# A change to a kernel

A Trainium2 kernel in Tile for eight cores. Each change is traced through the code before it is run; then its result is given, and at the end why.

## The inputs

From the reference program:

~~~python
kernel_name = 'mk_seq_postln_d1_jaxref_r8_d602ba'
_drawn_inputs = setup_float32
def setup_float32(seed: int=0):
    np.random.seed(seed)
    _w = jnp.asarray
    def _L0_attn_setup():
        import jax, jax.numpy as jnp
        import numpy as np
        DIM = 128
        N_HEADS = 16
        B, T = (2, 256)
        key = jax.random.key(0)
        ks = jax.random.split(key, 9)
        s = 1.0 / np.sqrt(DIM)
        return {'x': jax.random.normal(ks[0], (B, T, DIM), dtype=jnp.float32), 'Wq': jax.random.normal(ks[1], (DIM, DIM), dtype=jnp.float32) * s, 'bq': jnp.zeros((DIM,), dtype=jnp.float32), 'Wk': jax.random.normal(ks[2], (DIM, DIM), dtype=jnp.float32) * s, 'bk': jnp.zeros((DIM,), dtype=jnp.float32), 'Wv': jax.random.normal(ks[3], (DIM, DIM), dtype=jnp.float32) * s, 'bv': jnp.zeros((DIM,), dtype=jnp.float32), 'Wo': jax.random.normal(ks[4], (DIM, DIM), dtype=jnp.float32) * s, 'bo': jnp.zeros((DIM,), dtype=jnp.float32)}
    _L0_attn_in = _L0_attn_setup()
    def _L0_ffn_setup():
        import jax, jax.numpy as jnp
        import numpy as np
        B, S, D, E, F = (2, 128, 128, 14, 256)
        key = jax.random.key(0)
        k0, k1, k2, k3 = jax.random.split(key, 4)
        h = jax.random.normal(k0, (B, S, D), jnp.float32)
        gate_w = jax.random.normal(k1, (E, D), jnp.float32) * 0.02
        w1 = jax.random.normal(k2, (E, D, F), jnp.float32) * (1.0 / np.sqrt(D).astype(np.float32))
        b1 = jnp.zeros((E, F), jnp.float32)
        w2 = jax.random.normal(k3, (E, F, D), jnp.float32) * (1.0 / np.sqrt(F).astype(np.float32))
        b2 = jnp.zeros((E, D), jnp.float32)
        return {'h': h, 'gate_w': gate_w, 'w1': w1, 'b1': b1, 'w2': w2, 'b2': b2}
    _L0_ffn_in = _L0_ffn_setup()
    _d = {'L0_attn_x': _L0_attn_in['x'], 'L0_attn_Wq': _L0_attn_in['Wq'], 'L0_attn_bq': _L0_attn_in['bq'], 'L0_attn_Wk': _L0_attn_in['Wk'], 'L0_attn_bk': _L0_attn_in['bk'], 'L0_attn_Wv': _L0_attn_in['Wv'], 'L0_attn_bv': _L0_attn_in['bv'], 'L0_attn_Wo': _L0_attn_in['Wo'], 'L0_attn_bo': _L0_attn_in['bo'], 'L0_ffn_gate_w': _L0_ffn_in['gate_w'], 'L0_ffn_w1': _L0_ffn_in['w1'], 'L0_ffn_b1': _L0_ffn_in['b1'], 'L0_ffn_w2': _L0_ffn_in['w2'], 'L0_ffn_b2': _L0_ffn_in['b2']}
    _x0 = _d['L0_attn_x']
    _d['L0_attn_x'] = jax.random.normal(jax.random.fold_in(jax.random.key(0), 1), (8, 512, 128), dtype=_x0.dtype)
    del _x0
    return _d
def setup_float32(seed=0):
    import zlib
    import numpy as np
    out = dict(_drawn_inputs(seed))
    spreads = {'L0_attn_bq': (0.0, 0.63),
     'L0_attn_bk': (0.0, 0.8),
     'L0_attn_bv': (0.0, 0.1),
     'L0_attn_bo': (0.0, 0.1),
     'L0_ffn_b1': (0.0, 0.348),
     'L0_ffn_b2': (0.0, 0.1)}
    factors = {}
    for name, (base, spread) in spreads.items():
        noise = np.random.default_rng([zlib.crc32(name.encode()), seed]).standard_normal(out[name].shape)
        drawn = base * np.exp(spread * noise) if base else spread * noise
        out[name] = jnp.asarray(drawn.astype(out[name].dtype))
    for name, factor in factors.items():
        out[name] = (out[name] * factor).astype(out[name].dtype)
    return out
def setup_inputs():
    return {k: jnp.asarray(v).astype(jnp.bfloat16) for k, v in setup_float32(0).items()}
~~~

## The kernel

This version passes the check below.

~~~python
import math
import concourse.bass as bass
import concourse.tile as tile
import concourse.replica_groups as rg
from concourse import mybir
F32 = mybir.dt.float32
BF = mybir.dt.bfloat16
U32 = mybir.dt.uint32
I32 = mybir.dt.int32
ALU = mybir.AluOpType
ACTF = mybir.ActivationFunctionType
AX = mybir.AxisListType
PSUM = bass.MemoryType.PSUM
ENG = mybir.EngineType
D = 128
T = 512
H = 16
E = 14
F = 256
CQ = 20.0
CK = 8.5
SAFE = 1.0e31
SCALE = 1.0 / math.sqrt(float(D))
EPS = 1e-5
def input_shard_spec():
    return {"L0_attn_x": (("core_a", "core_b", "hbm"), None, None)}
def kernel(tc, ins, outs):
    nc = tc.nc
    out = outs[0]
    x_d = ins["L0_attn_x"]
    with (
        tc.tile_pool(name="const", bufs=1) as cp,
        tc.tile_pool(name="work", bufs=2) as wp,
        tc.tile_pool(name="pt", bufs=6) as ppool,
        tc.tile_pool(name="big", bufs=2, space=PSUM) as big,
        tc.tile_pool(name="small", bufs=2, space=PSUM) as small,
        tc.tile_pool(name="accp", bufs=2, space=PSUM) as accp,
        tc.tile_pool(name="dp", bufs=3, space=bass.MemoryType.DRAM) as dp,
        tc.tile_pool(name="hgp", bufs=7) as hgp,
    ):
        def c(shape, dt, name):
            return cp.tile(shape, dt, name=name)
        xq = c([128, 4, D], BF, "xq")
        wn = c([128, 4, D], BF, "wn")
        brow = c([128, 2, D], BF, "brow")
        xn = c([128, 4, D], BF, "xn")
        gn = c([128, D], BF, "gn")
        b2n = c([128, D], BF, "b2n")
        w1 = c([128, E, F], BF, "w1")
        w1l = c([128, E, F], BF, "w1l")
        w2 = c([128, E, 2, D], BF, "w2")
        bpad = c([128, 2, 2, 8, 16], BF, "bpad")
        wz = c([128, 512], BF, "wz")
        onesq = c([128, 128], BF, "onesq")
        warm = c([1, 2], F32, "warm")
        ident = c([128, 128], BF, "ident")
        wqp = c([128, 2, 2, 8, 16], BF, "wqp")
        hmask = c([128, 8, 128], BF, "hmask")
        va = c([128, 4, H, 9], BF, "va")
        mhalf = c([128, 1], F32, "mhalf")
        econ = c([128, 1], F32, "econ")
        epsc = c([128, 1], F32, "epsc")
        iota = c([128, E], F32, "iota")
        kT = c([128, 2, T], BF, "kT")
        qT = c([128, 2, T], BF, "qT")
        Qm = c([128, 4, H, 128], BF, "Qm")
        xT = c([128, 4, 128], BF, "xT")
        xTf = xT[:].rearrange("p b t -> p (b t)")
        wT = c([128, 2, 128], BF, "wT")
        gT = c([128, E], BF, "gT")
        bqk = c([128, 2], F32, "bqk")
        x1T = c([128, 2, 4, 128], BF, "x1T")
        x1 = c([128, 4, 128], F32, "x1")
        hl = c([128, 2, 4, 128], BF, "hl")
        wTt = c([128, 4, 128], BF, "wTt")
        web = c([128, 2, 128], BF, "web")
        wb = c([128, 3, E, 128], BF, "wb")
        wb3 = c([128, E, 128], BF, "wb3")
        good = c([1, 1], F32, "good")
        chk = c([128, 4, H], F32, "chk")
        ind = c([128, 2, 2, 1024], BF, "ind")
        goods = c([1, 8, 1], F32, "goods")
        least = c([1, 1], I32, "least")
        def load():
            nc.vector.memset(warm[:], 0.0)
            nc.vector.memset(bpad[:], 0.0)
            nc.vector.memset(bpad[0:1, 1, :, :, 8:10], 1.0)
            nc.vector.memset(bpad[0:1, 1, :, :, 10:14], 8.0)
            nc.vector.memset(bpad[0:1, 0, :, :, 10:14], -17.75)
            nc.gpsimd.memset(wz[:], 0.0)
            nc.gpsimd.memset(gn[:], 0.0)
            nc.gpsimd.memset(b2n[:], 0.0)
            nc.vector.memset(brow[:], 0.0)
            nc.scalar.activation(warm[:, 1:2], warm[:, 0:1], ACTF.Exp)
            sy = nc.sync
            sy.dma_start(out=xq[:], in_=x_d[0].rearrange("(p b) d -> p b d", b=4))
            sy.dma_start(out=wn[:, 1], in_=ins["L0_attn_Wk"][:, :])
            sy.dma_start(out=wn[:, 0], in_=ins["L0_attn_Wq"][:, :])
            for t, nm in enumerate(("L0_attn_bq", "L0_attn_bk")):
                sy.dma_start(out=bpad[0:1, t].rearrange("o g h i -> o (g h) i")[:, :, 0:8],
                             in_=ins[nm][:].rearrange("(o a i) -> o a i", o=1, i=8))
            sy.dma_start(out=wn[:, 2], in_=ins["L0_attn_Wv"][:, :])
            sy.dma_start(out=wn[:, 3], in_=ins["L0_attn_Wo"][:, :])
            sy.dma_start(out=brow[0:1, 0], in_=ins["L0_attn_bv"][:].unsqueeze(0))
            sy.dma_start(out=gn[0:E], in_=ins["L0_ffn_gate_w"][:, :])
            sy.dma_start(out=brow[0:1, 1], in_=ins["L0_attn_bo"][:].unsqueeze(0))
            for sp in range(2):
                sy.dma_start(out=xn[sp * 64:(sp + 1) * 64],
                             in_=x_d[0].rearrange("(b a s) d -> s a b d", b=4, s=2)[sp])
            sy.dma_start(
                out=w1l[:],
                in_=ins["L0_ffn_w1"][:, D - 1, :].unsqueeze(0).to_broadcast([128, E, F]),
            )
            sy.dma_start(out=w1[0:127], in_=ins["L0_ffn_w1"][:, 0:127, :].rearrange("e d f -> d e f"))
            sy.dma_start(out=w1[127:128], in_=ins["L0_ffn_b1"][:, :].unsqueeze(0))
            sy.dma_start(out=b2n[0:E], in_=ins["L0_ffn_b2"][:, :])
            sy.dma_start(out=w2[:], in_=ins["L0_ffn_w2"][:, :, :].rearrange("e (f h) d -> f e h d", h=2))
            nc.gpsimd.memset(ident[:], 0.0)
            nc.gpsimd.affine_select(
                out=ident[:], in_=ident[:], pattern=[[-1, 128]], compare_op=ALU.not_equal,
                fill=1.0, base=0, channel_multiplier=1)
            nc.vector.memset(wqp[:], 0.0)
            nc.vector.memset(onesq[:], 1.0)
            nc.vector.memset(hmask[:], 1.0)
            nc.gpsimd.affine_select(
                out=hmask[:], in_=hmask[:], pattern=[[-16, 8], [0, 128]], compare_op=ALU.is_ge,
                fill=0.0, base=0, channel_multiplier=1)
            nc.gpsimd.affine_select(
                out=hmask[:], in_=hmask[:], pattern=[[16, 8], [0, 128]], compare_op=ALU.is_ge,
                fill=0.0, base=15, channel_multiplier=-1)
            nc.vector.memset(va[:], 1.0)
            nc.vector.memset(epsc[:], EPS)
        tiles = [(0, 0, 0), (0, 0, 1), (1, 1, 0), (1, 0, 0), (1, 1, 1), (1, 0, 1)]
        for qb in (2, 3):
            for kb in ([0, 2, 1], [0, 3, 1, 2])[qb - 2]:
                for g in range(2):
                    tiles.append((qb, kb, g))
        sc, pt, av, nav = {}, {}, {}, {}
        def S(i):
            qb, kb, g = tiles[i]
            sc[i] = big.tile([128, 2, 512], F32, tag="b", name="sc")
            for hh in range(2):
                nc.tensor.matmul(
                    sc[i][:, hh], lhsT=kT[:, g, kb * 128:(kb + 1) * 128],
                    rhs=Qm[:, qb, g * 8 + hh * 4:g * 8 + hh * 4 + 4].rearrange("p h t -> p (h t)"),
                    start=True, stop=True)
        def X(i):
            qb, kb, g = tiles[i]
            pt[i] = ppool.tile([128, 8, 128], BF, tag="pt", name="pt")
            nc.scalar.activation(pt[i][:].rearrange("p h t -> p (h t)"),
                                 sc[i][:].rearrange("p a t -> p (a t)"), ACTF.Exp, scale=SCALE)
            if kb == qb:
                pv = pt[i][:].rearrange("p h (s a) -> p h s a", s=2)
                nc.gpsimd.affine_select(
                    out=pv, in_=pv, pattern=[[0, 8], [1, 2], [2, 64]], compare_op=ALU.is_ge,
                    fill=0.0, base=0, channel_multiplier=-1)
        def A(i):
            qb, kb, g = tiles[i]
            first = qb not in av
            nav[qb] = nav.get(qb, 0) + 1
            last = nav[qb] == 2 * qb + 2
            if first:
                av[qb] = accp.tile([128, H, 9], F32, tag="a", name=f"av{qb}")
            for h in range(8):
                nc.tensor.matmul(
                    av[qb][:, g * 8 + h], lhsT=pt[i][:, h], rhs=va[:, kb, g * 8 + h],
                    start=first and h == 0, stop=last and h == 7, skip_group_check=True)
        def ln_rs(r, tag):
            st = wp.tile([128, 6], F32, tag="st", name="st")
            mv = wp.tile([128, 2], F32, tag="mv", name="mv")
            nc.vector.bn_stats(st[:], r)
            nc.vector.bn_aggr(mv[:], st[:])
            rs = wp.tile([128, 1], F32, tag="rs", name="rs")
            nc.vector.tensor_scalar(rs[:], mv[:, 1:2], EPS, None, op0=ALU.add)
            nc.gpsimd.tensor_tensor(rs[:], rs[:], mhalf[:], op=ALU.pow)
            return mv, rs
        muls = []
        def fill():
            if muls:
                mul(muls.pop(0))
        def post(b, gap=(1, 1, 4, 1, 4), a=None):
            guard = a is None
            a = av[b] if guard else a
            rc = wp.tile([128, H], F32, tag="rc", name="rc")
            nc.vector.reciprocal(rc[:], a[:, :, 8])
            if guard and b < 3:
                nc.vector.tensor_tensor(chk[:, b], a[:, :, 8], rc[:], op=ALU.max)
            an = wp.tile([128, H, 8], BF, tag="an", name="an")
            nc.vector.tensor_tensor(an[:], a[:, :, 0:8], rc[:].unsqueeze(2).to_broadcast([128, H, 8]),
                                    op=ALU.mult)
            if guard and b == 3:
                nc.vector.tensor_tensor(chk[:, b], a[:, :, 8], rc[:], op=ALU.max)
            for _ in range(gap[0]):
                yield
            pat = small.tile([128, 128], BF, tag="s", name="pat")
            nc.tensor.transpose(pat[:], an[:].rearrange("p h i -> p (h i)"), ident[:])
            aT = wp.tile([128, 128], BF, tag="aT", name="aT")
            nc.vector.tensor_copy(aT[:], pat[:])
            for _ in range(gap[1]):
                yield
            po = small.tile([128, 128], F32, tag="s", name="po")
            nc.tensor.matmul(po[:], lhsT=onesq[:], rhs=brow[:, 1], start=True, stop=False)
            nc.tensor.matmul(po[:], lhsT=aT[:], rhs=wT[:, 1], start=False, stop=True)
            r = wp.tile([128, 128], F32, tag="r", name="r")
            nc.vector.tensor_tensor(r[:], po[:], xn[:, b], op=ALU.add)
            mv, rs = ln_rs(r[:], "a")
            if guard:
                fill()
            yield
            late = nc.gpsimd if guard and b == 3 else nc.vector
            late.tensor_scalar(x1[:, b], r[:], mv[:, 0:1], rs[:], op0=ALU.subtract, op1=ALU.mult)
            nc.vector.tensor_scalar(hl[:, 0, b, 0:127], r[:, 0:127], mv[:, 0:1], rs[:],
                                    op0=ALU.subtract, op1=ALU.mult)
            late.tensor_tensor(hl[:, 1, b], x1[:, b], hl[:, 0, b], op=ALU.subtract)
            for _ in range(gap[2] - 1):
                yield
            pxt = small.tile([128, 2, 128], BF, tag="s", name="pxt")
            for s in range(2):
                nc.tensor.transpose(pxt[:, s], hl[:, s, b], ident[:])
            nc.vector.tensor_copy(x1T[:, :, b], pxt[:])
            for _ in range(gap[3]):
                yield
            pl = small.tile([128, E], F32, tag="s", name="pl")
            for s in range(2):
                nc.tensor.matmul(pl[:], lhsT=x1T[:, s, b], rhs=gT[:], start=(s == 0), stop=(s == 1))
            lgt = wp.tile([128, E], F32, tag="lg", name="lg")
            lg = lgt[:]
            nc.vector.tensor_copy(lg, pl[:])
            m8 = wp.tile([128, 8], F32, tag="m8", name="m8")
            i8 = wp.tile([128, 8], U32, tag="i8", name="i8")
            nc.vector.max(m8[:], lg)
            u = wp.tile([128, 1], F32, tag="u", name="u")
            nc.vector.tensor_tensor(u[:], m8[:, 1:2], m8[:, 0:1], op=ALU.subtract)
            nc.gpsimd.tensor_tensor(u[:], econ[:], u[:], op=ALU.pow)
            nc.vector.max_index(i8[:], m8[:], lg)
            ix = wp.tile([128, 2], F32, tag="ix", name="ix")
            nc.vector.tensor_copy(ix[:], i8[:, 0:2])
            if guard:
                fill()
            yield
            dn = wp.tile([128, 1], F32, tag="dn", name="dn")
            nc.vector.tensor_scalar(dn[:], u[:], 1.0, 1e-10, op0=ALU.add, op1=ALU.max)
            nc.vector.reciprocal(dn[:], dn[:])
            slow = guard and b == 3
            if guard and b == 2:
                fill()
            if slow:
                yield
            wt = wp.tile([128, 2, E], F32, tag="wt", name="wt")
            nc.vector.tensor_scalar(wt[:, 0], iota[:], ix[:, 1:2], u[:], op0=ALU.is_equal, op1=ALU.mult)
            if slow:
                yield
            nc.vector.scalar_tensor_tensor(out=wt[:, 1], in0=iota[:], scalar=ix[:, 0:1], in1=wt[:, 0],
                                           op0=ALU.is_equal, op1=ALU.add)
            if slow:
                yield
            nc.vector.tensor_scalar(web[:, b % 2, 0:E], wt[:, 1], dn[:], None, op0=ALU.mult)
            for _ in range(gap[4] - 1):
                yield
            pwt = small.tile([128, 128], BF, tag="s", name="pwt")
            nc.tensor.transpose(pwt[:], web[:, b % 2], ident[:])
            nc.vector.tensor_copy(wTt[:, b], pwt[:])
            if b < 3:
                wd = dp.tile([E, 128], BF, tag="wd", name="wd")
                nc.sync.dma_start(out=wd[:], in_=wTt[0:E, b])
                nc.sync.dma_start(out=wb[:, b], in_=wd[:].unsqueeze(0).to_broadcast([128, E, 128]))
            yield
        def check():
            red = wp.tile([128, 1], F32, tag="red", name="red")
            okb = wp.tile([128, 1], BF, tag="okb", name="okb")
            for t in range(2):
                for j, (lim, op) in enumerate(((CQ, ALU.is_ge), (-CQ, ALU.is_le)) if t == 0 else
                                              ((CK, ALU.is_ge), (-CK, ALU.is_le))):
                    nc.vector.tensor_scalar(ind[:, t, j], (qT, kT)[t][:].rearrange("p g n -> p (g n)"), lim, None,
                                            op0=op)
                yield
            pnw = accp.tile([128, 512], F32, tag="a", name="pn")
            pn = pnw[:, 0:1]
            nc.tensor.matmul(pnw[:], lhsT=wz[:, 0:128], rhs=wz[:], start=True, stop=True)
            yield
            for j in range(32):
                nc.tensor.matmul(pn, lhsT=ind[:, j // 16, j // 8 % 2, j % 8 * 128:j % 8 * 128 + 128],
                                 rhs=onesq[:, 0:1], start=(j == 0), stop=(j == 31))
            yield
            nc.vector.tensor_reduce(red[:], chk[:].rearrange("p b h -> p (b h)"), axis=AX.X, op=ALU.max)
            yield
            nc.vector.tensor_scalar(red[:], red[:], SAFE, None, op0=ALU.is_le)
            yield
            nc.vector.scalar_tensor_tensor(out=okb[:], in0=pn, scalar=0.5, in1=red[:],
                                           op0=ALU.is_lt, op1=ALU.mult)
            yield
            pc = small.tile([1, 1], F32, tag="s", name="pc")
            nc.tensor.matmul(pc[:], lhsT=okb[:], rhs=onesq[:, 0:1], start=True, stop=True)
            nc.vector.tensor_copy(good[:], pc[:])
            yield
        def redo():
            ctr = wp.tile([128, 128], BF, tag="ctr", name="ctr")
            cv = ctr[:].rearrange("p (s a) -> p s a", s=2)
            nc.gpsimd.memset(ctr[:], 0.0)
            nc.gpsimd.affine_select(out=cv, in_=cv, pattern=[[1, 2], [2, 64]], compare_op=ALU.is_ge,
                                    fill=-1.0e30, base=0, channel_multiplier=-1)
            L = wp.tile([128, 1024], BF, tag="L", name="L")
            nc.vector.memset(L[:], 0.0)
            for t in range(2):
                for g in range(2):
                    pq = small.tile([128, 512], F32, tag="s", name="pq")
                    nc.tensor.matmul(pq[:], lhsT=wqp[:, t, g].rearrange("p h i -> p (h i)"), rhs=xTf[:, :],
                                     start=True, stop=False, skip_group_check=True)
                    for b in range(4):
                        nc.tensor.matmul(pq[:, b * 128:b * 128 + 128],
                                         lhsT=bpad[:, t, g].rearrange("p h i -> p (h i)"), rhs=onesq[:],
                                         start=False, stop=(b == 3), skip_group_check=True)
                    if t == 1:
                        nc.vector.tensor_copy(kT[:, g], pq[:])
                        continue
                    nc.vector.tensor_copy(qT[:, g].rearrange("p (b s a) -> p b s a", s=2, a=64),
                                          pq[:].rearrange("p (b a s) -> p b s a", s=2, a=64))
                    for b in range(4):
                        nc.vector.tensor_tensor(
                            Qm[:, b, g * 8:g * 8 + 8],
                            qT[:, g, b * 128:b * 128 + 128].unsqueeze(1).to_broadcast([128, 8, 128]),
                            hmask[:], op=ALU.mult)
            for qb in range(4):
                m = wp.tile([128, H], F32, tag="m", name="m")
                w = (qb + 1) * 128
                for h in range(H):
                    sp = small.tile([128, 512], F32, tag="s", name="sp")
                    nc.tensor.matmul(sp[:, 0:w], lhsT=Qm[:, qb, h], rhs=kT[:, h // 8, 0:w],
                                     start=True, stop=False, skip_group_check=True)
                    nc.tensor.matmul(sp[:, w - 128:w], lhsT=ctr[:], rhs=ident[:],
                                     start=False, stop=True, skip_group_check=True)
                    nc.vector.tensor_reduce(m[:, h:h + 1], sp[:, 0:w], axis=AX.X, op=ALU.max)
                nc.vector.tensor_scalar(m[:], m[:], -1.0, None, op0=ALU.mult)
                for g in range(2):
                    mg = m[:, g * 8:g * 8 + 8]
                    nc.vector.tensor_copy(L[:, 8:1024:144], mg)
                    nc.vector.tensor_tensor(L[:, 9:1024:144], mg, L[:, 8:1024:144], op=ALU.subtract)
                    for hh in range(2):
                        z = small.tile([128, 4, 128], F32, tag="s", name="z")
                        for i in range(4):
                            hl_ = hh * 4 + i
                            nc.tensor.matmul(z[:, i], lhsT=L[:, hl_ * 128:hl_ * 128 + 128], rhs=ident[:],
                                             start=(i == 0), stop=(i == 3), skip_group_check=True)
                        q = Qm[:, qb, g * 8 + hh * 4:g * 8 + hh * 4 + 4]
                        nc.vector.tensor_tensor(q, q, z[:], op=ALU.add)
                ra = accp.tile([128, H, 9], F32, tag="a", name="ra")
                for kb in range(qb + 1):
                    for g in range(2):
                        p_ = ppool.tile([128, 8, 128], BF, tag="pt", name="p_")
                        for hh in range(2):
                            s_ = small.tile([128, 512], F32, tag="s", name="s_")
                            nc.tensor.matmul(
                                s_[:], lhsT=kT[:, g, kb * 128:(kb + 1) * 128],
                                rhs=Qm[:, qb, g * 8 + hh * 4:g * 8 + hh * 4 + 4].rearrange("p h t -> p (h t)"),
                                start=True, stop=True)
                            nc.scalar.activation(p_[:, hh * 4:hh * 4 + 4].rearrange("p h t -> p (h t)"), s_[:],
                                                 ACTF.Exp, scale=SCALE)
                        if kb == qb:
                            pv = p_[:].rearrange("p h (s a) -> p h s a", s=2)
                            nc.gpsimd.affine_select(
                                out=pv, in_=pv, pattern=[[0, 8], [1, 2], [2, 64]], compare_op=ALU.is_ge,
                                fill=0.0, base=0, channel_multiplier=-1)
                        for h in range(8):
                            nc.tensor.matmul(
                                ra[:, g * 8 + h], lhsT=p_[:, h], rhs=va[:, kb, g * 8 + h],
                                start=(kb == 0 and g == 0 and h == 0), stop=(kb == qb and g == 1 and h == 7),
                                skip_group_check=True)
                yield qb, ra
        with tc.manual_schedule(engines={ENG.PE, ENG.Activation, ENG.SP, ENG.Pool}):
            load()
            psx = big.tile([128, 4, 128], BF, tag="b", name="psx")
            pwarm = accp.tile([128, 512], F32, tag="a", name="pwarm")
            def dummy(w):
                nc.tensor.matmul(pwarm[:, 0:w], lhsT=wz[:, 0:128], rhs=wz[:, 0:w], start=True, stop=True)
            for _ in range(3):
                dummy(384)
            for b in range(4):
                nc.tensor.transpose(psx[:, b], xq[:, b], ident[:])
            nc.vector.tensor_copy(xT[:, 0].rearrange("p (t b) -> p b t", b=4), psx[:, :, 0:32])
            psw = {}
            for i in (1, 0):
                psw[i] = small.tile([128, 128], BF, tag="s", name="psw")
                nc.tensor.transpose(psw[i][:], wn[:, i], ident[:])
            dummy(256)
            nc.scalar.copy(wqp[:, 1, :, :, 0:8], psw[1][:].rearrange("p (g h i) -> p g h i", g=2, h=8))
            nc.vector.tensor_copy(wqp[:, 0, :, :, 0:8], psw[0][:].rearrange("p (g h i) -> p g h i", g=2, h=8))
            nc.scalar.copy(xTf[:, 128:512].rearrange("p (t b) -> p b t", b=4), psx[:, :, 32:128])
            def wrow(t, g):
                return wqp[:, t, g].rearrange("p h i -> p (h i)")
            def brw(t, g):
                return bpad[:, t, g].rearrange("p h i -> p (h i)")
            ps0 = {}
            for t in (1, 0):
                ps0[t] = accp.tile([128, 2, 128], F32, tag="a", name="ps0")
                for g in range(2):
                    nc.tensor.matmul(ps0[t][:, g], lhsT=wrow(t, g), rhs=xT[:, 0], start=(g == 0), stop=False,
                                     skip_group_check=True)
            for t in (0, 1):
                for g in range(2):
                    nc.tensor.matmul(ps0[t][:, g], lhsT=brw(t, g), rhs=onesq[:], start=False, stop=True,
                                     skip_group_check=True)
            psb = small.tile([128, 2], F32, tag="s", name="psb")
            for k in range(2):
                nc.tensor.matmul(psb[:, k:k + 1], lhsT=brw(1, k),
                                 rhs=onesq[:, 0:1], start=(k == 0), stop=(k == 1), skip_group_check=True)
            nc.scalar.copy(kT[:, :, 0:128], ps0[1][:])
            def clipk(v):
                nc.vector.tensor_scalar(v, v, CK, -CK, op0=ALU.min, op1=ALU.max)
            nc.gpsimd.memset(mhalf[:], -0.5)
            nc.gpsimd.memset(econ[:], math.e)
            nc.gpsimd.memset(web[:], 0.0)
            nc.gpsimd.memset(hl[:, 0, :, 127:128], 1.0)
            nc.gpsimd.iota(iota[:], pattern=[[1, E]], base=0, channel_multiplier=0,
                           allow_small_or_imprecise_dtypes=True)
            nc.scalar.copy(bqk[:], psb[:])
            def mask(qb, g, h0, nh):
                nc.vector.tensor_tensor(
                    Qm[:, qb, g * 8 + h0:g * 8 + h0 + nh],
                    qT[:, g, qb * 128:qb * 128 + 128].unsqueeze(1).to_broadcast([128, nh, 128]),
                    hmask[:, h0:h0 + nh], op=ALU.mult)
            psk = {}
            def proj(t, g):
                psk[t, g] = small.tile([128, 384], F32, tag="s", name="ps")
                nc.tensor.matmul(psk[t, g][:], lhsT=wrow(t, g), rhs=xTf[:, 128:512], start=True, stop=(t == 1),
                                 skip_group_check=True)
                if t == 0:
                    nc.tensor.matmul(psk[t, g][:], lhsT=brw(t, g),
                                     rhs=onesq[:].unsqueeze(1).to_broadcast([128, 3, 128]),
                                     start=False, stop=True, skip_group_check=True)
            for g in range(2):
                nc.vector.tensor_scalar(qT[:, g, 0:128].rearrange("p (s a) -> p s a", s=2),
                                        ps0[0][:, g].rearrange("p (a s) -> p s a", s=2), CQ, -CQ,
                                        op0=ALU.min, op1=ALU.max)
                mask(0, g, 0, 4)
                if g == 0:
                    clipk(kT[:, :, 0:128])
                mask(0, g, 4, 4)
            for g in range(2):
                proj(1, g)
                nc.scalar.activation(kT[:, g, 128:512], psk[1, g][:], ACTF.Identity, bias=bqk[:, g:g + 1])
            S(0)
            proj(0, 0)
            S(1)
            proj(0, 1)
            psw2 = small.tile([128, 2, 128], BF, tag="s", name="psw2")
            for i in range(2):
                nc.tensor.transpose(psw2[:, i], wn[:, 2 + i], ident[:])
            for g in range(2):
                nc.vector.tensor_scalar(qT[:, g, 128:512].rearrange("p (b s a) -> p b s a", s=2, a=64),
                                        psk[0, g][:].rearrange("p (b a s) -> p b s a", s=2, a=64), CQ, -CQ,
                                        op0=ALU.min, op1=ALU.max)
                if g == 0:
                    clipk(kT[:, :, 128:256])
                mask(1, g, 0, 4)
                mask(1, g, 4, 4)
            clipk(kT[:, :, 256:512])
            X(0)
            X(1)
            S(2)
            nc.scalar.copy(wT[:], psw2[:])
            psv = accp.tile([128, 4, 128], F32, tag="a", name="psv")
            for b in range(4):
                nc.tensor.matmul(psv[:, b], lhsT=xT[:, b], rhs=wT[:, 0], start=(b == 0), stop=False,
                                 skip_group_check=True)
                nc.tensor.matmul(psv[:, b], lhsT=onesq[:], rhs=brow[:, 0], start=False, stop=(b == 3),
                                 skip_group_check=True)
            nc.vector.tensor_copy(va[:, :, :, 0:8], psv[:].rearrange("p b (h i) -> p b h i", h=H))
            posts = []
            n = len(tiles)
            avq = []
            clip = check()
            order = [1]
            def step():
                for p in list(posts)[::order[0]]:
                    with tc.high_priority():
                        done = next(p, "end") == "end"
                    if done:
                        posts.remove(p)
            sube = [0]
            subdep = []
            def w1sub():
                e = sube[0]
                if e < E:
                    sube[0] += 1
                    t = nc.vector.tensor_tensor(w1[0:127, e], w1[0:127, e], w1l[0:127, e], op=ALU.subtract)
                    tc.add_manual_dep(
                        t.ins, subdep[0].name,
                        mybir.DependencyInfo(mybir.DependencyClass.NoSync, mybir.DependencyReason.DATA),
                        reason="order")
            def runav(i):
                for d, j in sorted(avq):
                    if d > i:
                        break
                    avq.remove((d, j))
                    A(j)
                    qb = tiles[j][0]
                    if qb == 1 and not subdep:
                        subdep.append(gtc.ins)
                    if nav[qb] == 2 * qb + 2:
                        posts.append(post(qb, ((1, 1, 4, 1, 4), (1, 2, 4, 2, 4), (2, 1, 4, 1, 7), (1, 1, 6, 2, 3))[qb]))
            NP = E // 2
            chunks = [(qb, 1, e0, min(4, E - e0)) for qb in range(4) for e0 in range(0, E, 4)]
            N2 = len(chunks)
            hp, hg, y = {}, {}, {}
            def w1m(k):
                qb, nq, e0, ne = chunks[k]
                hp[k] = big.tile([128, 1024], F32, tag="b", name="hp")
                w = nq * 128
                for i in range(2 * ne):
                    e, fh = divmod(i, 2)
                    nc.tensor.matmul(hp[k][:, i * w:(i + 1) * w], lhsT=w1[:, e0 + e, fh:F:2],
                                     rhs=x1T[:, 0, qb:qb + nq].rearrange("p b t -> p (b t)"),
                                     start=(i * w % 512 == 0), stop=True, skip_group_check=True)
            def gelu(k):
                qb, nq, e0, ne = chunks[k]
                hg[k] = hgp.tile([128, 1024], BF, tag="hg", name="hg")
                w = 2 * ne * nq * 128
                nc.scalar.activation(hg[k][:, 0:w], hp[k][:, 0:w], ACTF.Gelu)
            def yinit(b):
                if True:
                    y[b] = accp.tile([128, 128], F32, tag="a", name="y")
                v = yv(b)
                nc.tensor.matmul(v, lhsT=wTt[:, b], rhs=b2n[:], start=True, stop=False, skip_group_check=True)
                for s in range(2):
                    nc.tensor.matmul(v, lhsT=ident[:], rhs=hl[:, s, b], start=False, stop=False,
                                     skip_group_check=True)
            def yv(b):
                return y[b][:]
            def bcast(k):
                qb, nq, e0, ne = chunks[k]
                wbp = small.tile([128, 4, 128], F32, tag="s", name="wbp")
                for e in range(ne):
                    nc.tensor.matmul(wbp[:, e], lhsT=ident[:, e0 + e:e0 + e + 1].to_broadcast([128, 128]),
                                     rhs=wTt[:, qb], start=(e == 0), stop=(e == ne - 1), skip_group_check=True)
                yield
                nc.scalar.copy(wb3[:, e0:e0 + ne], wbp[:, 0:ne])
                yield
            def mul(k):
                qb, nq, e0, ne = chunks[k]
                v = hg[k][:, 0:ne * 256].rearrange("p (e f t) -> p e f t", e=ne, f=2)
                nc.vector.tensor_tensor(
                    v, v, (wb3[:, e0:e0 + ne] if qb == 3 else wb[:, qb, e0:e0 + ne]).unsqueeze(2).to_broadcast(
                        [128, ne, 2, 128]), op=ALU.mult)
            def w2m(k):
                qb, nq, e0, ne = chunks[k]
                w = nq * 128
                for q in range(nq):
                    for i in range(2 * ne):
                        e, fh = divmod(i, 2)
                        nc.tensor.matmul(
                            yv(qb),
                            lhsT=hg[k][:, i * w + q * 128:i * w + (q + 1) * 128], rhs=w2[:, e0 + e, fh],
                            start=False,
                            stop=(fh == 1 and e0 + e == E - 1), skip_group_check=True)
            def fin(b, o, act):
                r = wp.tile([128, 128], F32, tag="r2", name="r2")
                nc.vector.tensor_scalar(r[:], yv(b), -100.0, 100.0, op0=ALU.max, op1=ALU.min)
                late = nc.vector if act else nc.gpsimd
                late.tensor_tensor(r[:], r[:], x1[:, b], op=ALU.add)
                yield
                st = wp.tile([128, 6], F32, tag="st", name="st")
                mv = wp.tile([128, 2], F32, tag="mv", name="mv")
                nc.vector.bn_stats(st[:], r[:])
                yield
                nc.vector.bn_aggr(mv[:], st[:])
                yield
                rs = wp.tile([128, 1], F32, tag="rs", name="rs")
                if not act:
                    nc.vector.tensor_scalar(rs[:], mv[:, 1:2], EPS, None, op0=ALU.add)
                    nc.gpsimd.tensor_tensor(rs[:], rs[:], mhalf[:], op=ALU.pow)
                else:
                    nc.scalar.activation(rs[:], mv[:, 1:2], ACTF.Sqrt, bias=epsc[:])
                    nc.vector.reciprocal(rs[:], rs[:])
                yield
                late.tensor_scalar(o, r[:], mv[:, 0:1], rs[:], op0=ALU.subtract, op1=ALU.mult)
            for i in range(n):
                if i == n - 1:
                    w1m(0)
                step()
                if i >= 2:
                    X(i)
                if 2 < i + 2 < n:
                    S(i + 2)
                if i == 0:
                    psg = small.tile([128, 128], BF, tag="s", name="psg")
                    nc.tensor.transpose(psg[:], gn[:], ident[:])
                    gtc = nc.vector.tensor_copy(gT[:], psg[:, 0:E])
                if i < 4:
                    mask(2 + i // 2, i % 2, 0, 8)
                if i in (5, 6):
                    next(clip)
                avq.append((i + (3 if tiles[i][0] == tiles[i][1] else 1), i))
                runav(i)
                if i >= 6:
                    w1sub()
        with tc.manual_schedule(engines={ENG.DVE, ENG.PE, ENG.Activation, ENG.SP, ENG.Pool}):
            ob = [c([128, 128], BF, f"ob{b}") for b in range(4)]
            runav(99)
            step()
            w1m(1)
            next(clip)
            bc = []
            nxt = 0
            gelu(0)
            fins = []
            order[0] = -1
            for k in range(N2 + 1):
                if k + 1 < N2:
                    gelu(k + 1)
                    if bc:
                        next(bc.pop())
                if k == N2:
                    nc.scalar.activation(warm[:, 1:2], warm[:, 0:1], ACTF.Sqrt)
                if k == 0:
                    step()
                while nxt <= min(N2 - 1, 1 if k == 0 else k if k < 10 else k - 1):
                    muls.append(nxt)
                    nxt += 1
                if k < 13:
                    for f in fins:
                        next(f, None)
                while k > 9 and muls:
                    fill()
                if k >= 13:
                    for f in fins:
                        next(f, None)
                def down():
                    for j in range(N2):
                        if min(j + 2, max(j + 1, 14)) == k:
                            if j % 4 == 0:
                                yinit(j // 4)
                            w2m(j)
                if k == 13:
                    down()
                if k + 2 < N2:
                    w1m(k + 2)
                step()
                if 7 <= k < 11:
                    bc.append(bcast(k + 5))
                    next(bc[-1])
                while muls and muls[0] < k:
                    fill()
                if k != 13:
                    down()
                step()
                if k in (0, 2, 3, 4, 6):
                    next(clip)
                if k in (6, 10, 13):
                    fins.append(fin(k // 4 - 1, ob[k // 4 - 1][:], False))
                for f in fins:
                    next(f, None)
            for f in fins:
                for _ in f:
                    pass
            for _ in fin(3, ob[3][:], True):
                pass
        every = [c([64, 7, 2, 128], BF, f"every{h}") for h in range(4)]
        def send(cc, h, o):
            for arm in tc.SwitchCoreId([ENG.Pool, ENG.SP], n=128):
                base = arm.logical - arm.logical % 8
                rank = arm.logical % 8
                phys = [rg.logical_to_physical_core_id(base + k, 0) for k in range(8)]
                masks = [rg.get_dma_mask_from_physical(phys[k], phys[0]) for k in range(8)]
                if rank != 0:
                    peer = rg.CoreAddress.from_physical(phys[0])
                    for sp in range(2):
                        cc.remote_dma(every[h][:, rank - 1, sp], o[sp * 64:(sp + 1) * 64],
                                      remote_sem=cc.sems[h], pid=peer.pnc, routing_id=peer.rid,
                                      dma_engine_mask=masks[rank])
                else:
                    if h == 0:
                        cc.wait_entry_barrier(synchronizes=[every[0][:]])
                    for sp in range(2):
                        nc.sync.dma_start(
                            out=out[0, h * 128:h * 128 + 128, :].rearrange("(a s) d -> s a d", s=2)[sp],
                            in_=o[sp * 64:(sp + 1) * 64])
                    cc.wait_inc(cc.sems[h], 2 * sum(bin(m).count("1") for m in masks[1:]),
                                acquire=[every[h][:]])
                    nc.sync.dma_start(
                        out=out[1:8, h * 128:h * 128 + 128, :].rearrange("r (a s) d -> a r (s d)", s=2),
                        in_=every[h][:].rearrange("a r s d -> a r (s d)"))
        group = [list(range(8))]
        with tc.collective(replica_groups=group, shared_outs=[e[:] for e in every] + [goods[:]], sems=5) as cc:
            inc = cc.remote_dma_broadcast_einops(goods[:], good[:], remote_sem=cc.sems[4], repeat="R p f -> S p R f")
            for h, o in enumerate(ob):
                send(cc, h, o)
            cc.wait_inc(cc.sems[4], inc, acquire=[goods[:]])
        nc.vector.tensor_reduce(least[:], goods[:].rearrange("o r f -> o (r f)"), axis=AX.X, op=ALU.min)
        ok = nc.values_load(least[0:1, 0:1])
        with tc.If(ok < 128, preferred_fallthrough_block=False):
            for qb, ra in redo():
                for _ in post(qb, a=ra[:]):
                    pass
            for k in range(N2):
                w1m(k)
                gelu(k)
                if k >= 12:
                    for _ in bcast(k):
                        pass
                mul(k)
                if k % 4 == 0:
                    yinit(k // 4)
                w2m(k)
                if k % 4 == 3:
                    for _ in fin(k // 4, ob[k // 4][:], False):
                        pass
            with tc.collective(replica_groups=group, shared_outs=[e[:] for e in every], sems=4) as cc:
                for h, o in enumerate(ob):
                    send(cc, h, o)
~~~

## The check

Each version is built for the chip and then run in the instruction-level simulator with its race detector on. The run must end, and the outputs must be finite and agree with the reference within bounds. A version can fail by a data race, a semaphore race, a deadlock, NaN or inf, wrong values, a read of memory that it has not written, or a refusal by the build. The simulator fills memory that was never written with NaN and refuses most reads of bytes that still belong to an earlier tile. Tile gives a tile its slot at its first write; tiles of one tag take their slots in the order in which the code first writes them, while other ready work may be reordered; a deadlock over slots is found when the kernel is built.

## Change 1, to the kernel above

~~~diff
--- before.py
+++ after.py
@@ -497,7 +497,7 @@
                     if qb == 1 and not subdep:
                         subdep.append(gtc.ins)
                     if nav[qb] == 2 * qb + 2:
-                        posts.append(post(qb, ((1, 1, 4, 1, 4), (1, 2, 4, 2, 4), (2, 1, 4, 1, 7), (1, 1, 6, 2, 3))[qb]))
+                        posts.append(post(qb, ((1, 1, 4, 1, 4), (1, 2, 4, 2, 3), (2, 1, 4, 1, 8), (1, 1, 8, 2, 2))[qb]))
             NP = E // 2
             chunks = [(qb, 1, e0, min(4, E - e0)) for qb in range(4) for e0 in range(0, E, 4)]
             N2 = len(chunks)
@@ -613,7 +613,7 @@
                     nc.scalar.activation(warm[:, 1:2], warm[:, 0:1], ACTF.Sqrt)
                 if k == 0:
                     step()
-                while nxt <= min(N2 - 1, 1 if k == 0 else k if k < 10 else k - 1):
+                while nxt <= min(N2 - 1, k + 1 if k < 3 else k if k < 10 else k - 1):
                     muls.append(nxt)
                     nxt += 1
                 if k < 13:
@@ -621,6 +621,8 @@
                         next(f, None)
                 while k > 9 and muls:
                     fill()
+                if k == 14:
+                    fins.append(fin(2, ob[2][:], False))
                 if k >= 13:
                     for f in fins:
                         next(f, None)
@@ -638,14 +640,14 @@
                 if 7 <= k < 11:
                     bc.append(bcast(k + 5))
                     next(bc[-1])
-                while muls and muls[0] < k:
+                while muls and muls[0] < (4 if k < 3 else k):
                     fill()
                 if k != 13:
                     down()
                 step()
                 if k in (0, 2, 3, 4, 6):
                     next(clip)
-                if k in (6, 10, 13):
+                if k in (6, 10):
                     fins.append(fin(k // 4 - 1, ob[k // 4 - 1][:], False))
                 for f in fins:
                     next(f, None)
~~~

### Trace

1. The hunks in order.
 - Gap tuples: `post(1)` ends in 3 instead of 4, and `post(2)` in 8 instead of 7. `post(3)` goes from `(1, 1, 6, 2, 3)` to `(1, 1, 8, 2, 2)`. This moves PE/DVE work on tag "s", `x1T`, `web`, `wTt` and `wb`.
 - Append bound for `muls`: `k + 1 if k < 3`. It touches `hg` and `wb`.
 - `fin(2)` is now created at k=14, before the `next` pass. It touches `y[2]`, `ob[2]` and the wp tags.
 - Drain bound: `4 if k < 3 else k`.
 - 13 leaves the list that creates `fin`.

2. Chunks: 4 blocks by e0 = 0, 4, 8, 12, so N2=16, and chunks 12 to 15 have qb=3. Does an early `mul` precede its gelu? At k=0 the list gets 0 and 1, with gelu(0) and gelu(1) already written. At k=1 it gets 2, after gelu(2). At k=2 it gets 3, after gelu(3). At k=3 nothing is added, and k=4 adds 4 as before. `gelu(k + 1)` at the top of each trip closes this.

3. Is `wb[:, 0]` written before mul(0)? Tiles 0 and 1 are diagonal, so their A runs at i=3 and 4, and `post(0)` first advances at i=5. Its yields before `pwt` number 1+1+1+3+1+1+3=11, so the 12th advance, at i=16, writes `wTt[:, 0]` and issues both DMAs. Tile orders the multiply after the load.

4. `post(1)`: the last A for qb=1 is tile 4 at i=7, so the first advance is at i=8 and the 12th at i=19. Yields before `pwt` are 1+2+1+3+2+1+2=12, so it comes on the 13th, just after `runav(99)`. `yinit(1)` at k=6 and mul(4) at k≥4 come later.

5. `post(2)`: A(9) and A(11) both come due at i=12, so the first advance is at i=13 and the 7th at i=19. The 8th follows `runav(99)`, and k=0 has the 9th to 11th. Yields before `pwt` are 2+1+1+3+1+1+7=16, so it falls on the 17th, the second step of k=3. `mul(8)` and `yinit(2)` (k=10) are later, so this extra delay is harmless.

6. `post(3)`: there are 20 tiles. A(19) is due at 20, so `runav(99)` appends the generator and the `step()` after it is advance 1. Trip k=0 has three steps (advances 2, 3, 4). From then on trip k has advances 2k+3 and 2k+4, so k=7 has 17 and 18.

7. Where does `wTt[:, 3]` get written? New yields before `pwt`: gap[0] 1, gap[1] 1, the LN yield 1, `gap[2] - 1`=7, gap[3] 2, the routing yield 1, three `slow` yields, `gap[4] - 1`=1. That is 17, so `nc.vector.tensor_copy(wTt[:, b], pwt[:])` comes on advance 18, the second step of k=7. The old tuple gave 1+1+1+5+2+1+3+2=16, hence advance 17, the first step of k=7.

8. Who reads it first? In trip 7 the order is `w1m(9)`, `step()` (advance 17), then `bc.append(bcast(k + 5))` and `next(bc[-1])`, and the second `step()` only later. `bcast(12)` issues matmuls with `rhs=wTt[:, qb]`, qb=3, in that `next`. So four matmuls read `wTt[:, 3]` before the instruction that writes it has been traced.

9. Could anything else have filled those bytes? `wTt` is a bufs=1 constant; its only writer is `post`, by b, and there is no memset. `post(0..2)` write columns 0 to 2 alone. Tile derives dependencies from traced order, so the later copy waits for this read and not the reverse; PE order is manual. The read is ordered, hence no race, but the bytes are unwritten.

10. The consequence: `wbp` takes NaN, the Activation copy carries it to `wb3[:, 0:4]`, mul(12) puts it in `hg[12]`, and w2m(12) accumulates it into `y[3]`. Chunk 13's broadcast, at k=8, follows the write and is sound.

11. Remaining places. `x1T[:, :, 3]` is written on advance 11 (k=4), while w1m(12) is traced at k=10. w2m(11) runs in `down()` at k=13, so `fin(2)` at k=14 reads a finished `y[2]`; `yinit(3)` comes later in that trip, with `y[1]` already read by `fin(1)`. `fins` is drained after the loop, so `ob[2]` is complete before `send`. Nothing fails here.

12. The one fault is certain on every schedule: `bcast(12)` at k=7 reads `wTt[:, 3]` one step before its first write. The forecast is a read of never-written memory, with NaN following from it if the read is let through.

Verdict before the run: it reads memory that it has not written, or goes out of bounds (chance of passing: 3 in 100).

### Result

The version read memory that it had not written, or went out of bounds.

~~~text
concourse.bass_interp.WorkerFailure: Worker process crashed during simulation: 1 (exit code 1), 2 (exit code 1), 3 (exit code 1), 4 (exit code 1), 5 (exit code 1), 6 (exit code 1), 7 (exit code 1), 8 (exit code 1)
Worker 1 raised RuntimeError: Attempt to read data for sbuf tensor wTt_148 (id: 37) accessed memory that's uninitialized
(The other workers' errors are in this exception's `raised`, and on stderr.)
~~~

## Trying a fix

Steps 7 and 8 found it: the message's `wTt_148` is `wTt`, whose block 3 `bcast(12)` reads on advance 17's side of the write at 18. The repair must remove one yield before `pwt`; making the tuple's 8 a 7 keeps its other entries and the `web`-to-`pwt` gap.

~~~diff
--- before.py
+++ after.py
@@ -498,5 +498,5 @@
                         subdep.append(gtc.ins)
                     if nav[qb] == 2 * qb + 2:
-                        posts.append(post(qb, ((1, 1, 4, 1, 4), (1, 2, 4, 2, 3), (2, 1, 4, 1, 8), (1, 1, 8, 2, 2))[qb]))
+                        posts.append(post(qb, ((1, 1, 4, 1, 4), (1, 2, 4, 2, 3), (2, 1, 4, 1, 8), (1, 1, 7, 2, 2))[qb]))
             NP = E // 2
             chunks = [(qb, 1, e0, min(4, E - e0)) for qb in range(4) for e0 in range(0, E, 4)]
~~~

The yields before `pwt` in `post(3)` become 1+1+1+6+2+1+3+1=16, so the copy into `wTt[:, 3]` falls on advance 17, before `bcast(12)` in trip 7. The transpose into `pxt` moves to advance 10, after `hl` at advance 4 and before `w1m(12)` at k=10. No tile or slot is added. The early multiplies and the later `fin(2)` keep their order, so a hidden second fault is the small remaining risk. Chance of passing: 93 in 100.

The patched version passed the check.

The run confirms that 16 yields before `pwt` let `wTt[:, 3]` be written in time; it was not run on a chip. This cures the fault and gives up one of the two steps that the change added to `gap[2]`. "The repair must remove one yield before `pwt`" is too strong: moving the first `next` of `bcast(12)` behind the second `step()` of its trip would also put the read after the write. The other hunks were run only together, not one by one.

## Why change 1 failed

The deciding rule comes from the code and the message: Tile derives order from the order written, so a read written before its only writer finds unwritten bytes. Before the change, 16 yields put the copy on advance 17, the `step()` just before `bcast(12)`, and that protected the read. A chip would be harmed too: by the code, leftover bytes would become the block's routing weights for experts 0 to 3 (not run).

The trace in hindsight. The forecast of the trace was right, and steps 6 to 8 decided it. Recounted, the old tuple's 16 yields, `post(1)`'s 12, `post(2)`'s 16 and `post(0)`'s 11 all hold. The result settles that the read is refused outright, so the NaN path of step 10 was never reached. The patched version keeps the changed `mul` bounds and the later `fin(2)` (first advanced in k=14 instead of at the end of k=13), closed in steps 2 and 11, and passes the simulator's check with them. No second fault showed.

To carry over. When yield counts in a generator are changed, recount the advance on which each of its writes is issued, and compare it with the place of the first reader in the written order, also where that reader stands between two advances of one loop trip.
